# A change to a kernel

A Trainium2 kernel in Tile. Each change is traced through the code before it is run; then its result is given, and at the end why.

## The inputs

From the reference program:

~~~python
kernel_name = 'mk_adaln_ffn_d1_seqx_r2_4aee00'
~~~

The reference program's inputs, by name, type and shape:

~~~text
x: float32 [4, 1024, 1024]
fside_BxSxS_0: float32 [4, 1024, 1024]
cond_512: float32 [4, 256]
L0_cond_w: float32 [1024]
L0_cond_u: float32 [1024]
L0_ffn_w_r: float32 [1024]
L0_ffn_b_r: float32 []
L0_ffn_w1: float32 [1024, 4096]
L0_ffn_b1: float32 [4096]
L0_ffn_w2: float32 [4096, 1024]
L0_ffn_b2: float32 [1024]
~~~

## The kernel

This version passes the check below.

~~~python
from contextlib import ExitStack
from itertools import chain
import numpy as np
import concourse.bass as bass
import concourse.tile as tile
from concourse import bass_isa, mybir
from concourse.masks import make_identity
from concourse._compat import with_exitstack
F32 = mybir.dt.float32
F16 = mybir.dt.float16
BF16 = mybir.dt.bfloat16
I32 = mybir.dt.int32
AF = mybir.ActivationFunctionType
ALU = mybir.AluOpType
AX = mybir.AxisListType
PSUM = bass.MemoryType.PSUM
DRAM = bass.MemoryType.DRAM
B, T, C, F, TD = 4, 1024, 1024, 4096, 256
K = T // 2
P = 128
NT = T // P
NC = C // P
NF = F // P
NS = K // P
G = 2
FG = NF // G
E30 = float(np.exp(np.float32(30.0)))
@with_exitstack
def adaln_ffn(ctx, tc, x, f, cond, cw, cu, w_r, b_r, w1, b1, w2, b2, out):
    nc = tc.nc
    V, A, PE, PL, SP = nc.vector, nc.scalar, nc.tensor, nc.gpsimd, nc.sync
    const = ctx.enter_context(tc.tile_pool(name="const", bufs=1))
    sm = ctx.enter_context(tc.tile_pool(name="sm", bufs=2))
    dram = ctx.enter_context(tc.tile_pool(name="dram", bufs=1, space=DRAM))
    wpool = ctx.enter_context(tc.tile_pool(name="wpool", bufs=4))
    rawp = ctx.enter_context(tc.tile_pool(name="rawp", bufs=3))
    first = ExitStack()
    pp1 = first.enter_context(tc.tile_pool(name="pp1", bufs=1))
    pp2 = first.enter_context(tc.tile_pool(name="pp2", bufs=2))
    pq = first.enter_context(tc.tile_pool(name="pq", bufs=1, space=PSUM))
    x_rows = x.rearrange("b t c -> (b t) c")
    out_rows = out.rearrange("b t c -> (b t) c")
    yscr = [dram.tile([T, C], F32, name=f"yscr{b}") for b in range(B)]
    w1s = [dram.tile([P, 4096], F16, name=f"w1s{i}") for i in range(16)]
    w2s = [dram.tile([P, 4096], F16, name=f"w2s{i}") for i in range(16)]
    ident = const.tile([P, P], F32, name="ident")
    make_identity(nc, ident)
    ones = const.tile([P, P], F32, name="ones")
    PL.memset(ones, 1.0)
    iota = const.tile([P, K], F16, name="iota")
    PL.iota(iota, pattern=[[1, K]], base=0, channel_multiplier=0, allow_small_or_imprecise_dtypes=True)
    tok = const.tile([P, NT], F16, name="tok")
    PL.iota(tok, pattern=[[P, NT]], base=0, channel_multiplier=1, allow_small_or_imprecise_dtypes=True)
    above = const.tile([P, P], F32, name="above")
    PL.affine_select(above, ones, pattern=[[1, P]], compare_op=ALU.is_gt, fill=0.0, base=0, channel_multiplier=-1)
    one = const.tile([P, 1], F16, name="one")
    PL.memset(one, 1.0)
    ngd = const.tile([P, 2], F32, name="ngd")
    PL.memset(ngd[:, 0:1], -1e-8)
    PL.memset(ngd[:, 1:2], 1e-8)
    junk_a = const.tile([P, T], BF16, name="junk_a")
    junk_v = const.tile([P, T], BF16, name="junk_v")
    cols = const.tile([P, NF + 2 * NC], F32, name="cols")
    b1c = cols[:, 0:NF]
    wc = cols[:, NF : NF + NC]
    uc = cols[:, NF + NC : NF + 2 * NC]
    small = pp1.tile([NF + 2 * NC, P], F32, name="small")
    A.dma_start(out=small[0:NF, :], in_=b1.rearrange("(a p) -> a p", p=P))
    A.dma_start(out=small[NF : NF + NC, :], in_=cw.rearrange("(a p) -> a p", p=P))
    A.dma_start(out=small[NF + NC : NF + 2 * NC, :], in_=cu.rearrange("(a p) -> a p", p=P))
    cnd = pp1.tile([P, B, TD], F32, name="cnd")
    A.dma_start(out=cnd, in_=cond.rearrange("(o b) t -> o b t", o=1).to_broadcast([P, B, TD]))
    wr_b = const.tile([P, C], F32, name="wr_b")
    A.dma_start(out=wr_b, in_=w_r.rearrange("(o c) -> o c", o=1).to_broadcast([P, C]))
    b2_b = const.tile([P, C], F32, name="b2_b")
    A.dma_start(out=b2_b, in_=b2.rearrange("(o c) -> o c", o=1).to_broadcast([P, C]))
    br_b = const.tile([P, 1], F32, name="br_b")
    A.dma_start(out=br_b, in_=b_r.rearrange("(o c) -> o c", o=1).to_broadcast([P, 1]))
    psm = pq.tile([P, NF + 2 * NC], F32, name="psm", tag="num")
    PE.transpose(psm, small, ident[0 : NF + 2 * NC, 0 : NF + 2 * NC])
    V.tensor_copy(cols, psm)
    def step(gen):
        return next(gen, "end") if gen is not None else "end"
    def pow2_scale(dst, src, name):
        t = sm.tile([P, 1], I32, name=f"pw_t{name}", tag="pw_t")
        e = sm.tile([P, 2], I32, name=f"pw_e{name}", tag="pw_e")
        V.tensor_scalar(t, src.bitcast(I32), 23, None, ALU.logical_shift_right)
        V.tensor_scalar(t, t, 1, None, ALU.add)
        V.tensor_scalar(t, t, 1, None, ALU.logical_shift_right)
        V.tensor_scalar(e[:, 0:1], t, -1, 205, ALU.mult, ALU.add)
        V.tensor_scalar(e[:, 1:2], t, 49, None, ALU.add)
        V.tensor_scalar(dst.bitcast(I32), e, 23, None, ALU.logical_shift_left)
    def sum_all(dst, src, pool=None, tag="pm"):
        r = sm.tile([P, 1], F32, name="sa_r")
        V.tensor_reduce(r, src, AX.X, ALU.add)
        ps = (pool or pm).tile([P, 1], F32, name="sa_ps", tag=tag)
        PE.matmul(ps, ones, r, start=True, stop=True)
        V.tensor_copy(dst, ps)
    dec = const.tile([P, B, NC], F32, name="dec")
    ngc = const.tile([P, B], F32, name="ngc")
    b1n = const.tile([P, 1], F32, name="b1n")
    def decays():
        csum = const.tile([P, B], F32, name="csum")
        V.tensor_reduce(csum, cnd, AX.X, ALU.add)
        tf = const.tile([P, B], F32, name="tf")
        A.activation(tf, csum, AF.Tanh, scale=0.5)
        V.tensor_scalar(tf, tf, 0.5, 0.5, ALU.mult, ALU.add)
        dsc = const.tile([P, B], F32, name="dsc")
        V.tensor_scalar(dsc, tf, 0.5, 0.5, ALU.mult, ALU.add)
        V.tensor_scalar(ngc, tf, -0.1, -0.4, ALU.mult, ALU.add)
        dw = const.tile([P, NC], F32, name="dw")
        A.activation(dw, wc, AF.Exp)
        A.activation(dw, dw, AF.Exp, scale=-1.0)
        for b in range(B):
            V.tensor_scalar(dec[:, b, :], dw, dsc[:, b : b + 1], None, ALU.mult)
        b1s = sm.tile([P, 1], F32, name="b1s", bufs=1)
        A.activation(junk_a[:, 0:NF], b1c, AF.Square, accum_out=b1s)
        sum_all(b1n, b1s, pq, "num")
    w1r = w1.rearrange("(kc p) (i c) -> i p kc c", p=P, c=2 * P)
    w2r = w2.rearrange("(i a p) (h c) -> h i p a c", p=P, a=4, h=2)
    frob = [[const.tile([P, 1], F32, name=f"frob{k}{g}") for g in range(G)] for k in range(2)]
    wsc = [[const.tile([P, 2], F32, name=f"wsc{k}{g}") for g in range(G)] for k in range(2)]
    NCH = 16 // G
    def wload(k, i, name):
        raw = rawp.tile([P, 2048], F32, name=f"{name}{k}_{i}", tag="raw")
        if k == 0:
            SP.dma_start(out=raw.rearrange("p (a c) -> p a c", a=8), in_=w1r[i])
        else:
            SP.dma_start(out=raw.rearrange("p (a c) -> p a c", a=4), in_=w2r[i % 2, i // 2])
        return raw
    def weight_stats(k, g, pool=None, tag="pm"):
        st = const.tile([P, NCH], F32, name=f"st{k}{g}")
        raws = [wload(k, g * NCH, "raws")]
        for i in range(NCH):
            yield
            if i + 1 < NCH:
                raws.append(wload(k, g * NCH + i + 1, "raws"))
            A.activation(raws[i], raws[i], AF.Square, accum_out=st[:, i : i + 1])
        yield
        sum_all(frob[k][g], st, pool, tag)
        pow2_scale(wsc[k][g], frob[k][g], f"w{k}{g}")
    state = [dict() for _ in range(B)]
    def cond_tile(b, ct):
        st = state[b]
        if ct == 0:
            st["scp"] = sm.tile([P, NT, NC], F32, name="scp")
            st["sqp"] = sm.tile([P, NC], F32, name="sqp")
        cs = slice(ct * P, (ct + 1) * P)
        d = dec[:, b, ct : ct + 1]
        db_ = d.to_broadcast([P, T])
        v = {}
        def load():
            v["fk"] = cp2.tile([P, NT, P], F32, name="fk", tag="fk")
            if b == 1 and ct < 2:
                PL.tensor_copy(v["fk"][:, 0, 0:NS], state[0]["idx"])
            SP.dma_start(out=v["fk"], in_=f[b].rearrange("(n p) c -> p n c", p=P)[:, :, cs])
            v["xs"] = cp2.tile([P, NT, P], F32, name="xs", bufs=3)
            SP.dma_start(out=v["xs"], in_=x[b].rearrange("(n p) c -> p n c", p=P)[:, :, cs])
        def s0():
            v["kps"] = kps = pc.tile([P, T], F32, name="kps", tag="pc")
            for n in range(NT):
                PE.transpose(kps[:, n * P : (n + 1) * P], v["fk"][:, n, :], ident)
            v["ek"] = cp1.tile([P, T], F32, name="ek")
            A.activation(v["ek"], kps, AF.Exp)
            v["eu"] = cp1.tile([P, T], F32, name="eu")
            A.activation(v["eu"], kps, AF.Exp, bias=uc[:, ct : ct + 1])
        def s1():
            v["ekv"] = cp1.tile([P, T], F32, name="ekv")
            V.scalar_tensor_tensor(v["ekv"], v["ek"], E30, v["kps"], ALU.min, ALU.mult)
            v["euv"] = cp1.tile([P, T], F32, name="euv")
            V.scalar_tensor_tensor(v["euv"], v["eu"], E30, v["kps"], ALU.min, ALU.mult)
            V.tensor_scalar(v["ek"], v["ek"], E30, None, ALU.min)
            SP.dma_start(out=out[b].rearrange("(n p) c -> p n c", p=P)[:, :, cs], in_=v["xs"])
        def scan2(fw, bw, src):
            v[fw] = cp1.tile([P, T], F32, name=fw)
            V.tensor_tensor_scan(v[fw], db_, v[src], 0.0, ALU.mult, ALU.add)
            v[bw] = cp1.tile([P, T + 1], F32, name=bw)
            PL.memset(v[bw][:, T : T + 1], 0.0)
            V.tensor_tensor_scan(v[bw][:, 0:T][:, ::-1], db_, v[src][:, ::-1], 0.0, ALU.mult, ALU.add)
        def s2():
            scan2("df", "bb", "ek")
        def s3():
            scan2("nf", "nb", "ekv")
        def s4():
            df = v["df"]
            V.scalar_tensor_tensor(df, v["bb"][:, 1 : T + 1], d, df, ALU.mult, ALU.add)
            V.scalar_tensor_tensor(df, v["eu"], E30, df, ALU.min, ALU.add)
            V.tensor_scalar(df, df, 1e-8, None, ALU.max)
            v["r0"] = r0 = cp1.tile([P, T], F32, name="r0")
            A.preload_act_table_set("natural_log_exp_and_others")
            A.activation(r0, df, AF.Ln)
            A.activation(r0, r0, AF.Exp, scale=-1.0)
        def s4b():
            nf = v["nf"]
            V.scalar_tensor_tensor(nf, v["nb"][:, 1 : T + 1], d, nf, ALU.mult, ALU.add)
            V.tensor_tensor(nf, nf, v["euv"], ALU.add)
        def s5():
            df, nf, r0 = v["df"], v["nf"], v["r0"]
            V.tensor_tensor(df, df, r0, ALU.mult)
            V.scalar_tensor_tensor(nf, nf, ngc[:, b : b + 1], r0, ALU.mult, ALU.mult)
            V.scalar_tensor_tensor(nf, df, 2.0, nf, ALU.subtract, ALU.mult)
        def s6():
            v["qps"] = qps = pc.tile([P, NT, P], F32, name="qps", tag="pc")
            for n in range(NT):
                PE.transpose(qps[:, n, :], v["nf"][:, n * P : (n + 1) * P], ident)
            v["y"] = cp1.tile([P, NT, P], F32, name="y")
            A.activation(v["y"], v["xs"], AF.Tanh, scale=0.5)
        def s7():
            y = v["y"]
            V.scalar_tensor_tensor(y, y, 1.0, v["qps"], ALU.add, ALU.mult)
            for n in range(NT):
                V.scalar_tensor_tensor(
                    junk_v[:, n * P : (n + 1) * P], y[:, n, :], 1.0, wr_b[:, cs], ALU.mult, ALU.mult,
                    accum_out=st["scp"][:, n, ct : ct + 1],
                )
            A.activation(junk_a[:, 0:T], y.rearrange("p n c -> p (n c)"), AF.Square, accum_out=st["sqp"][:, ct : ct + 1])
        def s8():
            SP.dma_start(out=yscr[b].rearrange("(n p) c -> p n c", p=P)[:, :, cs], in_=v["y"])
        v.update(load=load, s0=s0, s1=s1, s2=s2, s3=s3, s4=s4, s4b=s4b, s5=s5, s6=s6, s7=s7, s8=s8)
        return v
    def cond_steps(b):
        tiles = [cond_tile(b, ct) for ct in range(NC)]
        tiles[0]["load"]()
        tiles[0]["s0"]()
        for i in range(NC + 1):
            t = tiles[i] if i < NC else None
            p = tiles[i - 1] if i else None
            if t:
                if i + 1 < NC:
                    tiles[i + 1]["load"]()
                t["s1"]()
                yield
            if p:
                p["s6"]()
            if t:
                t["s2"]()
                yield
                t["s4"]()
                yield
                t["s3"]()
                yield
            if p:
                p["s7"]()
            if t:
                t["s4b"]()
            yield
            if p:
                p["s8"]()
            if t:
                if i + 1 < NC:
                    tiles[i + 1]["s0"]()
                t["s5"]()
                yield
    def first_tile(ct):
        b = 0
        st = state[0]
        cs = slice(ct * P, (ct + 1) * P)
        d = dec[:, 0, ct : ct + 1]
        db_ = d.to_broadcast([P, T])
        v = {}
        def load():
            v["fk"] = pp2.tile([P, NT, P], F32, name="fk0")
            SP.dma_start(out=v["fk"], in_=f[b].rearrange("(n p) c -> p n c", p=P)[:, :, cs])
            v["xs"] = pp2.tile([P, NT, P], F32, name="xs0", bufs=3)
            SP.dma_start(out=v["xs"], in_=x[b].rearrange("(n p) c -> p n c", p=P)[:, :, cs])
        def s0():
            v["kps"] = kps = pq.tile([P, T], F32, name="kps0")
            for n in range(NT):
                PE.transpose(kps[:, n * P : (n + 1) * P], v["fk"][:, n, :], ident)
            v["ek"] = pp2.tile([P, T], F32, name="ek0")
            A.activation(v["ek"], kps, AF.Exp)
            v["eu"] = pp2.tile([P, T], F32, name="eu0")
            A.activation(v["eu"], kps, AF.Exp, bias=uc[:, ct : ct + 1])
            v["y"] = pp2.tile([P, NT, P], F32, name="y0")
            A.activation(v["y"], v["xs"], AF.Tanh, scale=0.5)
        def scan2(fw, bw, src):
            v[fw] = pp2.tile([P, T], F32, name=fw + "0")
            V.tensor_tensor_scan(v[fw], db_, v[src], 0.0, ALU.mult, ALU.add)
            v[bw] = pp2.tile([P, T + 1], F32, name=bw + "0")
            PL.memset(v[bw][:, T : T + 1], 0.0)
            V.tensor_tensor_scan(v[bw][:, 0:T][:, ::-1], db_, v[src][:, ::-1], 0.0, ALU.mult, ALU.add)
        def sums(name, fw, bw, last):
            v[name] = ps = pq.tile([P, NT, P], F32, name=name, bufs=2 if name == "den" else 1)
            for n in range(NT):
                sl = slice(n * P, (n + 1) * P)
                PE.matmul(ps[:, n, :], v[fw][:, sl], ident, start=True, stop=False)
                PE.matmul(ps[:, n, :], v[bw][:, n * P + 1 : (n + 1) * P + 1], v["dg"], start=False, stop=False)
                PE.matmul(ps[:, n, :], v[last][:, sl], ident, start=False, stop=True)
        def s1():
            v["ekv"] = pp1.tile([P, T], F32, name="ekv0")
            V.scalar_tensor_tensor(v["ekv"], v["ek"], E30, v["kps"], ALU.min, ALU.mult)
            v["euv"] = pp2.tile([P, T], F32, name="euv0")
            V.scalar_tensor_tensor(v["euv"], v["eu"], E30, v["kps"], ALU.min, ALU.mult)
            PL.tensor_scalar(v["ek"], v["ek"], E30, None, ALU.min)
            PL.tensor_scalar(v["eu"], v["eu"], E30, None, ALU.min)
            SP.dma_start(out=out[b].rearrange("(n p) c -> p n c", p=P)[:, :, cs], in_=v["xs"])
        def s2():
            v["dg"] = dg = pp2.tile([P, P], F32, name="dg0")
            PL.tensor_scalar(dg, ident, d, None, ALU.mult)
            scan2("df", "bb", "ek")
            scan2("nf", "nb", "ekv")
            sums("den", "df", "bb", "eu")
            sums("num", "nf", "nb", "euv")
        def s3():
            v["r0"] = r0 = pp1.tile([P, NT, P], F32, name="r00")
            A.preload_act_table_set("natural_log_exp_and_others")
            A.activation(r0, v["den"], AF.Relu, bias=ngd[:, 0:1])
            A.activation(r0, r0, AF.Ln, bias=ngd[:, 1:2])
            A.activation(r0, r0, AF.Exp, scale=-1.0)
        def s4():
            r0, y = v["r0"], v["y"]
            v["e"] = e = pp1.tile([P, NT, P], F32, name="e0")
            V.scalar_tensor_tensor(e, v["den"], 1e-8, r0, ALU.max, ALU.mult)
            V.scalar_tensor_tensor(r0, v["num"], ngc[:, b : b + 1], r0, ALU.mult, ALU.mult)
            V.scalar_tensor_tensor(e, e, 2.0, r0, ALU.subtract, ALU.mult)
            V.scalar_tensor_tensor(y, y, 1.0, e, ALU.add, ALU.mult)
            SP.dma_start(out=yscr[b].rearrange("(n p) c -> p n c", p=P)[:, :, cs], in_=y)
            for n in range(NT):
                V.scalar_tensor_tensor(
                    junk_v[:, n * P : (n + 1) * P], y[:, n, :], 1.0, wr_b[:, cs], ALU.mult, ALU.mult,
                    accum_out=st["scp"][:, n, ct : ct + 1],
                )
            A.activation(junk_a[:, 0:T], y.rearrange("p n c -> p (n c)"), AF.Square, accum_out=st["sqp"][:, ct : ct + 1])
        v.update(load=load, s0=s0, s1=s1, s2=s2, s3=s3, s4=s4)
        return v
    def first_cond(extra):
        st = state[0]
        st["scp"] = sm.tile([P, NT, NC], F32, name="scp")
        st["sqp"] = sm.tile([P, NC], F32, name="sqp")
        tiles = [first_tile(ct) for ct in range(NC)]
        tiles[0]["load"]()
        tiles[1]["load"]()
        tiles[0]["s0"]()
        for i in range(NC):
            if i + 2 < NC:
                tiles[i + 2]["load"]()
            tiles[i]["s1"]()
            if i == 0:
                decays()
                step(extra)
            if i:
                tiles[i - 1]["s3"]()
            if i + 1 < NC:
                tiles[i + 1]["s0"]()
            step(extra)
            tiles[i]["s2"]()
            if i:
                tiles[i - 1]["s4"]()
        tiles[-1]["s3"]()
        tiles[-1]["s4"]()
    def topk_steps(b):
        st = state[b]
        sc = sm.tile([P, NT], F32, name="sc")
        V.tensor_reduce(sc, st["scp"], AX.X, ALU.add)
        V.tensor_scalar(sc, sc, br_b, None, ALU.add)
        m = sm.tile([P, 1], F32, name="m")
        V.tensor_reduce(m, st["sqp"], AX.X, ALU.add)
        st["ma"] = ma = sm.tile([P, 1], F32, name="ma")
        PL.partition_all_reduce(ma, m, P, bass_isa.ReduceOp.max)
        sps = pc.tile([P, T], F32, name="sps", tag="pc")
        for n in range(NT):
            PE.transpose(sps[:, n * P : (n + 1) * P], sc[:, n : n + 1].to_broadcast([P, P]), ident)
        row = cp1.tile([P, T], F32, name="row", tag="euv")
        A.activation(row[:, 0 : T // 2], sps[:, 0 : T // 2], AF.Copy)
        V.tensor_copy(row[:, T // 2 : T], sps[:, T // 2 : T])
        yield
        st["ysc"] = ysc = sm.tile([P, 2], F32, name="ysc")
        pow2_scale(ysc, ma, f"y{b}")
        rk = pm.tile([P, NT], F32, name="rk", tag="pm")
        for n in range(NT):
            s = sc[:, n : n + 1]
            lo, hi = n * P, (n + 1) * P
            bt = cp2.tile([P, T + P], F16, name="bt")
            V.tensor_scalar(bt[:, 0:hi], row[:, 0:hi], s, None, ALU.is_lt)
            if hi < T:
                V.tensor_scalar(bt[:, hi:T], row[:, hi:T], s, None, ALU.is_le)
            V.scalar_tensor_tensor(bt[:, T : T + P], row[:, lo:hi], s, above, ALU.is_equal, ALU.mult)
            for i in range(NT):
                PE.matmul(rk[:, i : i + 1], bt[:, i * P : (i + 1) * P], one, start=(n == 0 and i == 0), stop=False)
            PE.matmul(rk[:, n : n + 1], bt[:, T : T + P], one, start=False, stop=(n == NT - 1))
            if n % 4 == 3:
                yield
        rank = sm.tile([P, NT], F32, name="rank")
        V.tensor_copy(rank, rk)
        ips = pm.tile([P, NS], F32, name="ips", tag="pm")
        for n in range(NT):
            hot = cp2.tile([P, K], F16, name="hot")
            V.tensor_scalar(hot, iota, rank[:, n : n + 1], None, ALU.is_equal)
            for s in range(NS):
                PE.matmul(
                    ips[:, s : s + 1], hot[:, s * P : (s + 1) * P], tok[:, n : n + 1],
                    start=(n == 0 and s == 0), stop=(n == NT - 1 and s == NS - 1),
                )
        st["idx"] = idx = sm.tile([P, NS], I32, name="idx")
        V.tensor_copy(idx, ips)
        st["idg"] = idg = sm.tile([P, NS], I32, name="idg", bufs=3)
        V.tensor_scalar(idg, ips, float(b * T), None, ALU.add)
        ysel = [None] * NS
        def gather(s):
            if b == 0:
                ysel[s] = ffn.tile([P, C], F32, name=f"ysel{s}", tag=f"xb{s}")
            else:
                ysel[s] = cp2.tile([P, C], F32, name=f"ysel{s}", tag="fk")
            PL.indirect_dma_start(
                out=ysel[s], out_offset=None, in_=yscr[b],
                in_offset=bass.IndirectOffsetOnAxis(ap=idx[:, s : s + 1], axis=0),
                bounds_check=T - 1, oob_is_err=False,
            )
        ahead = NS if b == 0 else 2
        for s in range(ahead):
            gather(s)
        yield
        yield
        st["xT"] = xT = ffn.tile([P, NC, 2, K], F16, name="xT")
        for s in range(NS):
            for h in range(2):
                ps = pm.tile([P, 4, P], F32, name="xps", tag="pm")
                for k in range(4):
                    kc = h * 4 + k
                    PE.transpose(ps[:, k, :], ysel[s][:, kc * P : (kc + 1) * P], ident)
                hi = xT[:, h * 4 : h * 4 + 4, 0, s * P : (s + 1) * P]
                lo = xT[:, h * 4 : h * 4 + 4, 1, s * P : (s + 1) * P]
                A.activation(hi, ps, AF.Copy, scale=st["ysc"][:, 0:1])
                V.scalar_tensor_tensor(lo, ps, st["ysc"][:, 0:1], hi, ALU.mult, ALU.subtract)
            if s + ahead < NS:
                gather(s + ahead)
            yield
    def base_load(b):
        st = state[b]
        st["xb"] = []
        for s in range(NS):
            t = ffn.tile([P, C], F32, name=f"xb{s}")
            PL.indirect_dma_start(
                out=t, out_offset=None, in_=x_rows,
                in_offset=bass.IndirectOffsetOnAxis(ap=st["idg"][:, s : s + 1], axis=0),
                bounds_check=B * T - 1, oob_is_err=False,
            )
            st["xb"].append(t)
    def base_bias(b, s):
        t = state[b]["xb"][s]
        V.tensor_tensor(t, t, b2_b, ALU.add)
    def h_scale(b, g):
        st = state[b]
        hb = sm.tile([P, 1], F32, name="hb")
        V.tensor_scalar(hb, st["ma"], frob[0][g], b1n, ALU.mult, ALU.add)
        V.tensor_scalar(hb, hb, 2.0, None, ALU.mult)
        hsc = sm.tile([P, 2], F32, name="hsc", bufs=3)
        pow2_scale(hsc, hb, f"h{b}{g}")
        iv1 = sm.tile([P, 1], F32, name="iv1", bufs=3)
        V.tensor_tensor(iv1, st["ysc"][:, 1:2], wsc[0][g][:, 1:2], ALU.mult)
        st["hsc"], st["iv1"] = hsc, iv1
    order = []
    for g in range(G):
        order += [(0, g * NCH + i) for i in range(NCH)]
        order += [(1, (g * NCH // 2 + i) * 2 + h) for h in range(2) for i in range(NCH // 2)]
    NO = len(order)
    wt_of = {}
    def fetch(n):
        if n >= NO * B or n in wt_of:
            return
        b, (k, i) = n // NO, order[n % NO]
        if b == 0:
            wt_of[n] = [wload(k, i, "raw"), None]
        else:
            wt = wpool.tile([P, 2, 2048], F16, name=f"w{k}_{i}", tag="w")
            SP.dma_start(out=wt.rearrange("p a c -> p (a c)"), in_=(w1s, w2s)[k][i])
            wt_of[n] = [None, wt]
    def convert(n, part):
        if n >= NO:
            return
        k, i = order[n]
        g = i // NCH
        if part == 0:
            wt_of[n][1] = wpool.tile([P, 2, 2048], F16, name=f"w{k}_{i}", tag="w")
        raw, wt = wt_of[n]
        sl = slice(part * 1024, part * 1024 + 1024)
        s = wsc[k][g][:, 0:1]
        A.activation(wt[:, 0, sl], raw[:, sl], AF.Copy, scale=s)
        V.scalar_tensor_tensor(wt[:, 1, sl], raw[:, sl], s, wt[:, 0, sl], ALU.mult, ALU.subtract)
    def store(n):
        if 0 <= n < NO:
            k, i = order[n]
            SP.dma_start(out=(w1s, w2s)[k][i], in_=wt_of[n][1].rearrange("p a c -> p (a c)"))
    def l1_slot(b, g, n, j, fl):
        st = state[b]
        fc = g * FG + fl
        wt = wt_of[n][1].rearrange("p l (k c) -> p l k c", k=8)
        xT, hsc, iv1 = st["xT"], st["hsc"], st["iv1"]
        ps = pm.tile([P, K], F32, name="l1", tag="pm")
        js = slice(j * P, (j + 1) * P)
        for kc in range(NC):
            PE.matmul(ps, wt[:, 0, kc, js], xT[:, kc, 0, :], start=(kc == 0), stop=False)
            PE.matmul(ps, wt[:, 0, kc, js], xT[:, kc, 1, :], start=False, stop=False)
            PE.matmul(ps, wt[:, 1, kc, js], xT[:, kc, 0, :], start=False, stop=(kc == NC - 1))
        ht = ffn.tile([P, 2, K], F16, name=f"h{fl}")
        st["hs"].append(ht)
        h32 = h32p.tile([P, K], F32, name="h32")
        def act():
            A.activation(h32, ps, AF.Gelu_apprx_tanh, bias=b1c[:, fc : fc + 1], scale=iv1)
            A.activation(ht[:, 0, :], h32, AF.Copy, scale=hsc[:, 0:1])
        def dve():
            V.scalar_tensor_tensor(ht[:, 1, :], h32, hsc[:, 0:1], ht[:, 0, :], ALU.mult, ALU.subtract)
        return act, dve
    def l2_slot(b, g, n, i, half, j):
        st = state[b]
        hs = st["hs"]
        wt = wt_of[n][1].rearrange("p l (a c) -> p l a c", a=4)
        last_i = i == NCH // 2 - 1
        for s in (2 * j, 2 * j + 1):
            if i == 0:
                st["acc"][s] = pm.tile([P, 512], F32, name="acc", tag="pm")
            acc = st["acc"][s]
            ss = slice(s * P, (s + 1) * P)
            for a in range(4):
                ht = hs[4 * i + a]
                PE.matmul(acc, ht[:, 0, ss], wt[:, 0, a, :], start=(i == 0 and a == 0), stop=False)
                PE.matmul(acc, ht[:, 0, ss], wt[:, 1, a, :], start=False, stop=False)
                PE.matmul(acc, ht[:, 1, ss], wt[:, 0, a, :], start=False, stop=(last_i and a == 3))
        if not last_i:
            return None
        iv2, hsl = st["iv2"], slice(half * 512, (half + 1) * 512)
        pairs = [(st["xb"][s], st["acc"][s]) for s in (2 * j, 2 * j + 1)]
        def fin():
            for xb, acc in pairs:
                V.scalar_tensor_tensor(xb[:, hsl], acc, iv2, xb[:, hsl], ALU.mult, ALU.add)
        return fin
    def scatter(b, s):
        st = state[b]
        PL.indirect_dma_start(
            out=out_rows, out_offset=bass.IndirectOffsetOnAxis(ap=st["idg"][:, s : s + 1], axis=0),
            in_=st["xb"][s], in_offset=None, bounds_check=B * T - 1, oob_is_err=False,
        )
    stats = weight_stats(0, 0, pq, "num")
    first_cond(stats)
    while step(stats) != "end":
        pass
    first.close()
    pc = ctx.enter_context(tc.tile_pool(name="pc", bufs=1, space=PSUM))
    pm = ctx.enter_context(tc.tile_pool(name="pm", bufs=6, space=PSUM))
    ffn = ctx.enter_context(tc.tile_pool(name="ffn", bufs=1))
    h32p = ctx.enter_context(tc.tile_pool(name="h32p", bufs=2))
    cp1 = ctx.enter_context(tc.tile_pool(name="cp1", bufs=1))
    cp2 = ctx.enter_context(tc.tile_pool(name="cp2", bufs=2))
    fetch(0)
    fetch(1)
    stats = weight_stats(1, 0)
    step(stats)
    for n, _ in enumerate(topk_steps(0)):
        if n == 3:
            convert(0, 0)
            convert(0, 1)
    h_scale(0, 0)
    later = []
    for b in range(B):
        st = state[b]
        st["acc"] = [None] * NS
        base_load(b)
        nxt = chain(cond_steps(b + 1), topk_steps(b + 1)) if b + 1 < B else None
        s = 0
        for g in range(G):
            st["hs"] = []
            work = [("l1", i, j, 0) for i in range(NCH) for j in range(2)]
            work += [("l2", i, j, h) for h in range(2) for i in range(NCH // 2) for j in range(2)]
            for kind, i, j, half in work:
                n = b * NO + s // 2
                if j == 0:
                    fetch(n + 2)
                    if n + 3 >= NO:
                        fetch(n + 3)
                if kind == "l2" and i == 0 and half == 0 and j == 0:
                    st["iv2"] = sm.tile([P, 1], F32, name="iv2")
                    V.tensor_tensor(st["iv2"], st["hsc"][:, 1:2], wsc[1][g][:, 1:2], ALU.mult)
                acts, dves = [q for q in later if q[0] == "a"], [q for q in later if q[0] == "v"]
                fins = [q for q in later if q[0] == "f"]
                later = []
                for q in acts + fins:
                    q[1]()
                if kind == "l1":
                    act, dve = l1_slot(b, g, n, j, 2 * i + j)
                    later += [("a", act), ("v", dve)]
                else:
                    fin = l2_slot(b, g, n, i, half, j)
                    if fin:
                        later.append(("f", fin))
                if n + 1 < NO:
                    convert(n + 1, j)
                if b == 0:
                    if j == 1:
                        store(n)
                    if s in (15, 31):
                        stats = weight_stats(*((0, 1) if s == 15 else (1, 1)))
                        step(stats)
                    elif s % 3 != 2:
                        step(stats)
                if nxt is not None:
                    step(nxt)
                for q in dves:
                    q[1]()
                if 4 <= s < 4 + NS:
                    base_bias(b, s - 4)
                if s == 30:
                    h_scale(b, 1)
                if s == 63 and b + 1 < B:
                    while step(nxt) != "end":
                        pass
                    h_scale(b + 1, 0)
                s += 1
        for q in later:
            q[1]()
        later = []
        for q in range(NS):
            scatter(b, q)
_INS = [
    'x', 'fside_BxSxS_0', 'cond_512', 'L0_cond_w', 'L0_cond_u', 'L0_ffn_w_r', 'L0_ffn_b_r',
    'L0_ffn_w1', 'L0_ffn_b1', 'L0_ffn_w2', 'L0_ffn_b2',
]
_OUTS = [((4, 1024, 1024), 'float32')]
def kernel(**inputs):
    import numpy as _np
    import concourse.bacc as _bacc
    import concourse.tile as _tile
    from concourse import mybir as _mybir
    from concourse.bass_utils import run_bass_kernel_spmd as _run
    nc = _bacc.Bacc("TRN2", target_bir_lowering=False, num_devices=1)
    arrays, args = {}, []
    for name in _INS:
        a = _np.ascontiguousarray(inputs[name])
        if a.ndim == 0:
            a = a.reshape(1)
        arrays[f"in_{name}_dram"] = a
        args.append(nc.dram_tensor(f"in_{name}_dram", a.shape, _mybir.dt.from_np(a.dtype), kind="ExternalInput").ap())
    for i, (shape, dtype) in enumerate(_OUTS):
        dt = _mybir.dt.from_np(_np.dtype(dtype))
        args.append(nc.dram_tensor(f"out_{i}_dram", shape, dt, kind="ExternalOutput").ap())
    with _tile.TileContext(nc) as tc:
        adaln_ffn(tc, *args)
    r = _run(nc, [arrays], core_ids=[0])
    got = tuple(r.results[0][f"out_{i}_dram"] for i in range(len(_OUTS)))
    return got[0]
~~~

## The check

Each version is built for the chip and then run in the instruction-level simulator with its race detector on. The run must end, and the outputs must be finite and agree with the reference within bounds. A version can fail by a data race, a semaphore race, a deadlock, NaN or inf, wrong values, a read of memory that it has not written, or a refusal by the build. The simulator fills memory that was never written with NaN and refuses most reads of bytes that still belong to an earlier tile. Tile gives a tile its slot at its first write; tiles of one tag take their slots in the order in which the code first writes them, while other ready work may be reordered; a deadlock over slots is found when the kernel is built.

## Change 1, to the kernel above

~~~diff
--- before.py
+++ after.py
@@ -65,20 +65,21 @@
     wc = cols[:, NF : NF + NC]
     uc = cols[:, NF + NC : NF + 2 * NC]
     small = pp1.tile([NF + 2 * NC, P], F32, name="small")
-    A.dma_start(out=small[0:NF, :], in_=b1.rearrange("(a p) -> a p", p=P))
-    A.dma_start(out=small[NF : NF + NC, :], in_=cw.rearrange("(a p) -> a p", p=P))
-    A.dma_start(out=small[NF + NC : NF + 2 * NC, :], in_=cu.rearrange("(a p) -> a p", p=P))
     cnd = pp1.tile([P, B, TD], F32, name="cnd")
-    A.dma_start(out=cnd, in_=cond.rearrange("(o b) t -> o b t", o=1).to_broadcast([P, B, TD]))
     wr_b = const.tile([P, C], F32, name="wr_b")
-    A.dma_start(out=wr_b, in_=w_r.rearrange("(o c) -> o c", o=1).to_broadcast([P, C]))
     b2_b = const.tile([P, C], F32, name="b2_b")
-    A.dma_start(out=b2_b, in_=b2.rearrange("(o c) -> o c", o=1).to_broadcast([P, C]))
     br_b = const.tile([P, 1], F32, name="br_b")
-    A.dma_start(out=br_b, in_=b_r.rearrange("(o c) -> o c", o=1).to_broadcast([P, 1]))
-    psm = pq.tile([P, NF + 2 * NC], F32, name="psm", tag="num")
-    PE.transpose(psm, small, ident[0 : NF + 2 * NC, 0 : NF + 2 * NC])
-    V.tensor_copy(cols, psm)
+    def small_inputs():
+        A.dma_start(out=small[0:NF, :], in_=b1.rearrange("(a p) -> a p", p=P))
+        A.dma_start(out=small[NF : NF + NC, :], in_=cw.rearrange("(a p) -> a p", p=P))
+        A.dma_start(out=small[NF + NC : NF + 2 * NC, :], in_=cu.rearrange("(a p) -> a p", p=P))
+        A.dma_start(out=cnd, in_=cond.rearrange("(o b) t -> o b t", o=1).to_broadcast([P, B, TD]))
+        A.dma_start(out=wr_b, in_=w_r.rearrange("(o c) -> o c", o=1).to_broadcast([P, C]))
+        A.dma_start(out=b2_b, in_=b2.rearrange("(o c) -> o c", o=1).to_broadcast([P, C]))
+        A.dma_start(out=br_b, in_=b_r.rearrange("(o c) -> o c", o=1).to_broadcast([P, 1]))
+        psm = pq.tile([P, NF + 2 * NC], F32, name="psm", tag="num")
+        PE.transpose(psm, small, ident[0 : NF + 2 * NC, 0 : NF + 2 * NC])
+        V.tensor_copy(cols, psm)
     def step(gen):
         return next(gen, "end") if gen is not None else "end"
     def pow2_scale(dst, src, name):
@@ -151,8 +152,6 @@
         v = {}
         def load():
             v["fk"] = cp2.tile([P, NT, P], F32, name="fk", tag="fk")
-            if b == 1 and ct < 2:
-                PL.tensor_copy(v["fk"][:, 0, 0:NS], state[0]["idx"])
             SP.dma_start(out=v["fk"], in_=f[b].rearrange("(n p) c -> p n c", p=P)[:, :, cs])
             v["xs"] = cp2.tile([P, NT, P], F32, name="xs", bufs=3)
             SP.dma_start(out=v["xs"], in_=x[b].rearrange("(n p) c -> p n c", p=P)[:, :, cs])
@@ -271,7 +270,9 @@
             A.activation(v["ek"], kps, AF.Exp)
             v["eu"] = pp2.tile([P, T], F32, name="eu0")
             A.activation(v["eu"], kps, AF.Exp, bias=uc[:, ct : ct + 1])
-            v["y"] = pp2.tile([P, NT, P], F32, name="y0")
+            PL.tensor_scalar(v["ek"], v["ek"], E30, None, ALU.min)
+            PL.tensor_scalar(v["eu"], v["eu"], E30, None, ALU.min)
+            v["y"] = pp2.tile([P, NT, P], F32, name="y0", bufs=3)
             A.activation(v["y"], v["xs"], AF.Tanh, scale=0.5)
         def scan2(fw, bw, src):
             v[fw] = pp2.tile([P, T], F32, name=fw + "0")
@@ -288,11 +289,9 @@
                 PE.matmul(ps[:, n, :], v[last][:, sl], ident, start=False, stop=True)
         def s1():
             v["ekv"] = pp1.tile([P, T], F32, name="ekv0")
-            V.scalar_tensor_tensor(v["ekv"], v["ek"], E30, v["kps"], ALU.min, ALU.mult)
+            V.tensor_tensor(v["ekv"], v["ek"], v["kps"], ALU.mult)
             v["euv"] = pp2.tile([P, T], F32, name="euv0")
-            V.scalar_tensor_tensor(v["euv"], v["eu"], E30, v["kps"], ALU.min, ALU.mult)
-            PL.tensor_scalar(v["ek"], v["ek"], E30, None, ALU.min)
-            PL.tensor_scalar(v["eu"], v["eu"], E30, None, ALU.min)
+            V.tensor_tensor(v["euv"], v["eu"], v["kps"], ALU.mult)
             SP.dma_start(out=out[b].rearrange("(n p) c -> p n c", p=P)[:, :, cs], in_=v["xs"])
         def s2():
             v["dg"] = dg = pp2.tile([P, P], F32, name="dg0")
@@ -329,15 +328,15 @@
         st["sqp"] = sm.tile([P, NC], F32, name="sqp")
         tiles = [first_tile(ct) for ct in range(NC)]
         tiles[0]["load"]()
+        small_inputs()
         tiles[1]["load"]()
         tiles[0]["s0"]()
+        decays()
+        step(extra)
         for i in range(NC):
             if i + 2 < NC:
                 tiles[i + 2]["load"]()
             tiles[i]["s1"]()
-            if i == 0:
-                decays()
-                step(extra)
             if i:
                 tiles[i - 1]["s3"]()
             if i + 1 < NC:
@@ -346,6 +345,7 @@
             tiles[i]["s2"]()
             if i:
                 tiles[i - 1]["s4"]()
+        step(extra)
         tiles[-1]["s3"]()
         tiles[-1]["s4"]()
     def topk_steps(b):
@@ -360,12 +360,12 @@
         sps = pc.tile([P, T], F32, name="sps", tag="pc")
         for n in range(NT):
             PE.transpose(sps[:, n * P : (n + 1) * P], sc[:, n : n + 1].to_broadcast([P, P]), ident)
+        st["ysc"] = ysc = sm.tile([P, 2], F32, name="ysc")
+        pow2_scale(ysc, ma, f"y{b}")
         row = cp1.tile([P, T], F32, name="row", tag="euv")
         A.activation(row[:, 0 : T // 2], sps[:, 0 : T // 2], AF.Copy)
         V.tensor_copy(row[:, T // 2 : T], sps[:, T // 2 : T])
         yield
-        st["ysc"] = ysc = sm.tile([P, 2], F32, name="ysc")
-        pow2_scale(ysc, ma, f"y{b}")
         rk = pm.tile([P, NT], F32, name="rk", tag="pm")
         for n in range(NT):
             s = sc[:, n : n + 1]
@@ -531,25 +531,28 @@
             in_=st["xb"][s], in_offset=None, bounds_check=B * T - 1, oob_is_err=False,
         )
     stats = weight_stats(0, 0, pq, "num")
-    first_cond(stats)
-    while step(stats) != "end":
-        pass
-    first.close()
-    pc = ctx.enter_context(tc.tile_pool(name="pc", bufs=1, space=PSUM))
-    pm = ctx.enter_context(tc.tile_pool(name="pm", bufs=6, space=PSUM))
-    ffn = ctx.enter_context(tc.tile_pool(name="ffn", bufs=1))
-    h32p = ctx.enter_context(tc.tile_pool(name="h32p", bufs=2))
-    cp1 = ctx.enter_context(tc.tile_pool(name="cp1", bufs=1))
-    cp2 = ctx.enter_context(tc.tile_pool(name="cp2", bufs=2))
-    fetch(0)
-    fetch(1)
-    stats = weight_stats(1, 0)
-    step(stats)
-    for n, _ in enumerate(topk_steps(0)):
-        if n == 3:
-            convert(0, 0)
-            convert(0, 1)
-    h_scale(0, 0)
+    with tc.manual_schedule():
+        first_cond(stats)
+        while step(stats) != "end":
+            pass
+        first.close()
+        pc = ctx.enter_context(tc.tile_pool(name="pc", bufs=1, space=PSUM))
+        pm = ctx.enter_context(tc.tile_pool(name="pm", bufs=6, space=PSUM))
+        ffn = ctx.enter_context(tc.tile_pool(name="ffn", bufs=1))
+        h32p = ctx.enter_context(tc.tile_pool(name="h32p", bufs=2))
+        cp1 = ctx.enter_context(tc.tile_pool(name="cp1", bufs=1))
+        cp2 = ctx.enter_context(tc.tile_pool(name="cp2", bufs=2))
+        fetch(0)
+        fetch(1)
+        stats = weight_stats(1, 0)
+        step(stats)
+        for n, _ in enumerate(topk_steps(0)):
+            if n == 0:
+                h_scale(0, 0)
+            if n == 3:
+                for p in range(2):
+                    convert(0, p)
+    tc.no_sync_barrier()
     later = []
     for b in range(B):
         st = state[b]
~~~

### Trace

1. Hunks in diff order.
 - The DMAs for `small`, `cnd`, `wr_b`, `b2_b`, `br_b`, the `psm` transpose and the `cols` copy move into `small_inputs()`.
 - `cond_tile.load` loses a GpSimd copy of `state[0]["idx"]` into `fk`.
 - `first_tile.s0` gains two GpSimd clamps of `ek`, `eu`; `y0` goes from 2 to 3 buffers.
 - `s1` becomes two plain `V.tensor_tensor` multiplies.
 - `first_cond` calls `small_inputs()`, runs `decays()` and `step(extra)` before the loop, and adds a `step(extra)` after the loop, ahead of `tiles[-1]["s3"]` and `["s4"]`.
 - `topk_steps` computes `ysc` before its first yield.
 - The lead phase sits in `tc.manual_schedule()`, `h_scale(0, 0)` moves to n == 0, and `tc.no_sync_barrier()` follows.

2. Small inputs. Are `cols` and `wr_b` written before they are read? `uc` is first read by `tiles[0]["s0"]`, after `small_inputs()`. `wc`, `b1c` and `cnd` are read in `decays()`, later still. `wr_b` is first read in `s4` of tile 0. `br_b` and `b2_b` are read after `first_cond`. `tiles[0]["load"]` needs none of them. `psm` is the first tile of tag `num`, and `V.tensor_copy(cols, psm)` finishes with it. Every name closes.

3. Removed copy. It put `idx` values into `fk[:, 0, 0:NS]`, and the DMA in the next line overwrites all of `fk`. It carried no data, only an edge that held the load back. `fk` keeps its writer, and the DMA-to-transpose dependency is traced on the tile. Closed.

4. Clamps. `ek = min(exp(k), E30)` is now made before the multiply by `kps`. Formerly `min` and `mult` were fused, so the product is the same. GpSimd reads and writes SBUF only, which is legal since it cannot access PSUM. `V.tensor_tensor(v["ekv"], v["ek"], v["kps"], ALU.mult)` has one SBUF and one PSUM input, within the limit the Trainium skill's page on PSUM gives for VectorE (at most one tensor input from PSUM). `euv` is the same. The scans and `sums` read clamped `ek` and `eu` as before.

5. Space for `y0`: one more slot is 8·128·4 = 4096 bytes. `pp2` holds fk 8K, xs 12K, ek, eu, df, nf, bb, nb and euv about 8K each, y 12K, dg 1K, so about 89K. `pp1` has about 17K, `wpool` 32K, `rawp` 24K, `const` under 20K. The sum is near 180K against about 208K usable. Closed.

6. Is the third `y0` slot meaningful? With order fixed per engine, `s0(i+1)` writes y(i+1) on ScalarE before `s4(i-1)` reads y(i-1), and y(i) is also live: three tiles. Three slots let y(i+1) wait only for y(i-2), whose readers in `s4(i-2)` precede it. That agrees with code whose engines now keep written order.

7. PSUM slots in `pq`: `kps0` 4 KiB is 2 banks, `den` with 2 buffers 4 banks, `num` with 1 buffer 2 banks. All 8 banks are taken, and `psm`, the `sa_ps` tiles and `num` share one slot. In the loop, trip i = 1: `s2(1)` has PE write num(1), which must wait for `s4(0)` to read num(0). VectorE's instructions in `s2(1)` are scans that need no `num`, so VectorE reaches `s4(0)`; its `r0` comes from `s3(0)`, already issued on ScalarE. PE then goes on. Trip 4 has the same shape with num(3), and trip 7 waits for `s4(6)`. The loop closes. `decays()` runs `sum_all(b1n, b1s, pq, "num")` after `psm` is finished and before num(0). Closed too.

8. The generator `weight_stats(0, 0, pq, "num")`, NCH = 8. Resume 1 loads raw 0 and yields. Resume 2 loads raw 1, squares raw 0. Resume 9 squares raw 7 and stops at the last `yield`. Resume 10 runs `sum_all(frob[0][0], st, pq, "num")` and `pow2_scale`. Calls now: one after `decays()`, eight in the loop, making 9, then the new one after the loop is number 10. Formerly resume 10 came from the `while step(stats) != "end"` loop, after `tiles[-1]["s4"]`.

9. What holds the `num` slot at call 10? Trip i = 7 ran `s2`, which writes num(7), then `s4(6)`. The reader of num(7) is `s4(7)`: `V.scalar_tensor_tensor(r0, v["num"], ngc[:, b : b + 1], r0, ...)`, written after call 10. `sum_all` emits `V.tensor_reduce(r, src, ...)`, `PE.matmul(ps, ones, r, ...)` as the first write of `sa_ps`, then `V.tensor_copy(dst, ps)`.

10. Does anything break that wait? The matmul needs the only `num` slot, which num(7) releases after its last accessor in `s4(7)` on VectorE. VectorE in written order is: `s4(6)`, `tensor_reduce`, `tensor_copy(frob, sa_ps)`, the `pow2_scale` operations, then `s4(7)`. The copy waits for the matmul, the matmul for `s4(7)`, and `s4(7)` stands behind the copy. The Trainium skill's page on PSUM says the VectorE queue is strict FIFO, so the chip cannot step past the copy either. No second buffer exists: `bufs=2 if name == "den" else 1`. A free scheduler could move `s4(7)` ahead of the copy; inside `tc.manual_schedule()` the written order stands, and the cycle stays.

11. If instead manual order is one global list, num(1) would already lack a slot in trip 1 at `s2(1)`, before `s4(0)`. That reading also ends in a slot deadlock.

12. Remaining places. `ysc` is set before the first yield, so `h_scale(0, 0)` at n == 0 finds `ma`, `ysc`, `frob[0][0]`, `wsc[0][0]` and `b1n` written. `hsc` and `iv1` with 3 buffers have room. `fetch(0)`, `fetch(1)` and the first raw of `weight_stats(1, 0)` fill the three `raw` slots; `convert(0, p)` reads the first without needing a fourth. No value fault appears.

13. Forecast: no wrong value or race is found, but the tenth resume claims the single `num` slot ahead of its reader on the same in-order engine. It is certain if written order is kept, and would show when the kernel is built. The only way out is a `manual_schedule` that still reorders VectorE, whose body is not printed.

Verdict before the run: it deadlocks (chance of passing: 12 in 100).

### Result

The version deadlocked.

~~~text
DeadlockException: Deadlock detected!
Tile sa_ps_1058 (needed by I-1059, InstMatmult from kernel.py::98) is waiting for a slot of tag 'num' of pool 'pq' (bufs=1); all of that tag's slots are held by num_1016.
If the tiles on a line above must be live at the same time, raise bufs= for their tag or give some of them another tag.
  line 638, in kernel: with _tile.TileContext(nc) as tc:
~~~

## Trying a fix

Steps 8 to 10 found this: sa_ps_1058, first written by matmul I-1059 from the tenth resume, waits for the one `num` slot held by num_1016, tile 7's num. Its reader follows in `s4`. The tag `kps0` is free by then and keeps the early call.

~~~diff
--- before.py
+++ after.py
@@ -531,5 +531,5 @@
             in_=st["xb"][s], in_offset=None, bounds_check=B * T - 1, oob_is_err=False,
         )
-    stats = weight_stats(0, 0, pq, "num")
+    stats = weight_stats(0, 0, pq, "kps0")
     with tc.manual_schedule():
         first_cond(stats)
~~~

The last readers of kps0 are the products in `s1(7)`, written before the tenth resume, so `sa_ps` gets that slot without waiting for `s4(7)`. The tag keeps one buffer and its two banks, and no later kps0 follows, so PSUM stays at 8 banks. The sum in `decays` keeps `num`, which is free there. The remaining risk is a fault after this point, hidden by the deadlock, in the top-k part or at the barrier. Chance of passing: 87 in 100.

The patched version passed the check.

The run confirms that the early tenth resume completes once `sa_ps` takes the `kps0` slot, and that no further fault was hidden behind the deadlock; the patched version was not run on a chip. The patch cures the fault for the check: it removes the circular wait, adds no order beyond what is needed and gives up no part of the change.

## Why change 1 failed

A tile keeps its slot until its last reader, and `num` has one slot by `bufs=2 if name == "den" else 1`. The rule is that no use of the holder may wait, through its engine's order or through its inputs, for an instruction that needs the next tile of the tag. Before the change the tenth resume came from `while step(stats) != "end"`, after `tiles[-1]["s4"]()`, and the order was not manual.

On a chip. The build stops while the instructions are being ordered, so no program exists and nothing reaches a chip.

The trace in hindsight. The forecast of a deadlock was right. Steps 8, 9 and 10 decide it and hold. Step 11 weighed manual order as one global list and expected a slot deadlock at `s2(1)`. The patched version keeps `s2(1)` ahead of `s4(0)` with one `num` slot and passes, so that reading is ruled out. The doubt in step 13, whether `manual_schedule` might still reorder VectorE past the copy, rested on a body that is not printed; the deadlock settles it for these lines.

To carry over. When a change fixes the written order and moves a call that takes a single-slot tag, count the generator's resumes and check that no use of the slot's previous tile waits for the new tile, be it behind an instruction on its own engine or through an input that another engine makes.
